# A change to a kernel

A Trainium2 kernel in raw Bass. Each change is traced through the code before it is run; then its result is given, and at the end why.

## The inputs

From the reference program:

~~~python
kernel_name = 'mk_prb_d1_jaxref_r8_7fc496'
~~~

The reference program's inputs, by name, type and shape:

~~~text
L0_attn_x: float32 [16, 256, 256]
L0_attn_Wq: float32 [256, 256]
L0_attn_Wkv: float32 [256, 64]
L0_attn_Wk: float32 [64, 256]
L0_attn_Wv: float32 [64, 256]
L0_attn_Wo: float32 [256, 256]
L0_ffn_gate_W_packed: int32 [2048, 128]
L0_ffn_gate_scales: float32 [2048, 8]
L0_ffn_up_W_packed: int32 [2048, 128]
L0_ffn_up_scales: float32 [2048, 8]
L0_ffn_down_W_packed: int32 [256, 1024]
L0_ffn_down_scales: float32 [256, 64]
~~~

## The kernel

This version passes the check below. Parts that the changes do not touch are left out, as marked.

~~~python
import numpy as np
import concourse.bass as bass
import concourse.mybir as mybir
from concourse.alu_op_type import AluOpType as ALU
from contextlib import ExitStack
ACT = mybir.ActivationFunctionType
F32, F16, U16, I32 = mybir.dt.float32, mybir.dt.float16, mybir.dt.uint16, mybir.dt.int32
P = 128
B, S, D = 16, 256, 256
H, HD = 16, 16
L = 64
WINDOW, PERSIST = 128, 16
MLP, BLOCK = 2048, 32
TT = S // P
KT = D // P
STEPS = 16
CHUNKS = MLP // (2 * P)
IN_FLIGHT = 3
KEPT = 8
PAIRS = 3
PROBS = 5
SPREAD = 3
EPS = 1e-5
UP = 256.0
DOWN = 1.0 / UP
MLP_UP = 64.0
MLP_DOWN = 1.0 / MLP_UP
VALUE_UP = 2.0 ** 14 * MLP_UP
MASKED = -1e30
GELU_CUBE = 0.044715
GELU_SLOPE = 0.7978845608028654
GATE, UPW, DOWNW = range(3)
# ... lines 33 to 35 left out
def column_of(step):
    half, slot = divmod(step, 8)
    return 8 * half + 2 * (slot % 4) + slot // 4
STEP = [(n % 4 // 2, n // 4 * 2 + n % 2) for n in range(2 * STEPS)] + [divmod(n, STEPS) for n in range(2 * STEPS, STEPS * B)]
SLOTS = STEPS * B + 4
LAG, END = 32, 247
START = [round(LAG + h * (END - LAG) / (STEPS * B - 1)) for h in range(STEPS * B)]
LATENT = [START[STEPS * b] - 14 for b in range(B)]
QUERIES, KEYS, VALUES = 2, 5, 7
# ... lines 45 to 50 left out
TOKENS = token_slots()
def heads_of(n):
    return [h for h in range(STEPS * B) if START[h] == n]
def last_head(b):
    return START[STEPS * b + STEPS - 1]
def used(slots, n):
    return sum(s < n for s in slots)
def last_step(b):
    return max(n for n in range(STEPS * B) if STEP[n][0] == b)
def layer(nc, x, wq, wkv, wk, wv, wo, packed, scales, out):
    ctx = ExitStack()
    with ctx:
        def sb(name, shape, dtype=F32):
            return ctx.enter_context(nc.sbuf_tensor(name, shape, dtype))
        def bank(name):
            return ctx.enter_context(nc.psum_tensor(name, [P, 512], F32))
        def sem(name):
            return ctx.enter_context(nc.semaphore(name))
        ident = sb("ident", [P, P])
# ... lines 70 to 82 left out
        A_WQ, A_WKV, A_WK, A_WV, A_WO, A_END = 0, 512, 768, 1024, 1280, 1792
# ... lines 84 to 98 left out
        spread = sb("spread", [P, 2 * S])
# ... lines 100 to 103 left out
        inter = sb("inter", [P, 3, S])
        i_hi = sb("i_hi", [P, 4, S], F16)
        i_lo = sb("i_lo", [P, 4, S], F16)
        ffn = sb("ffn", [P, 3, TT * D])
        o_sb = sb("o_sb", [P, TT * D])
        pk = sb("pk", [P, IN_FLIGHT, 3 * S], I32)
        sc = sb("sc", [P, IN_FLIGHT, 3 * S])
        sc_rows, give = sc[0:SPREAD * P // 16, SPREAD - 1, :], spread[0:SPREAD * P // 16, 0:SPREAD * P]
        moved = sb("moved", [P, 2, 3 * S], I32)
        value = sb("value", [P, 2, 3 * S], U16)
        wf = sb("wf", [P, 2, 2, 3 * S])
        w_hi = sb("w_hi", [P, CHUNKS, 2, 3, S], F16)
        w_lo = sb("w_lo", [P, CHUNKS, 2, 3, S], F16)
        q_dram = nc.dram_tensor("q_rows", [2, P, 4, 2 * S], F16, kind="Internal").ap()
        k_dram = nc.dram_tensor("k_rows", [2, P, 4, 2 * S], F16, kind="Internal").ap()
# ... lines 119 to 121 left out
        so = ctx.enter_context(nc.psum_tensor("so", [P, 1024], F32))
        sc_ps, o_ps = so[:, 0:512], so[:, 512:1024]
        m = bank("m")
        aw_loaded, aw_hi_done, aw_ready = [sem(f"aw_loaded{lot}") for lot in range(3)], sem("aw_hi_done"), sem("aw_ready")
        pk_loaded = [sem(f"pk_loaded{c}") for c in range(CHUNKS)]
        sc_rows_loaded, sc_spread, give_ready = sem("sc_rows_loaded"), sem("sc_spread"), sem("give_ready")
        decode, value_ready = sem("decode"), sem("value_ready")
        w_float = [sem(f"w_float{c}") for c in range(CHUNKS)]
        w_hi_done, w_ready = sem("w_hi_done"), sem("w_ready")
        const_step, const_ready = sem("const_step"), sem("const_ready")
        zero_ready, padded = sem("zero_ready"), sem("padded")
# ... lines 133 to 146 left out
        pv_done, o_normed = sem("pv_done"), sem("o_normed")
        o_hi_done, o_split, wo_done = sem("o_hi_done"), sem("o_split"), sem("wo_done")
        gu_done, sq_done, poly_done = sem("gu_done"), sem("sq_done"), sem("poly_done")
        gelu_first = sem("gelu_first")
        th_done, gelu_done, inter_done = sem("th_done"), sem("gelu_done"), sem("inter_done")
        i_hi_first, i_hi_done, i_split, down_done = sem("i_hi_first"), sem("i_hi_done"), sem("i_split"), sem("down_done")
        ffn_done, out_ready, out_stored = sem("ffn_done"), sem("out_ready"), sem("out_stored")
# ... lines 154 to 159 left out
        def _(sp):
            def load_tokens(b):
                if b > 1:
                    sp.wait_ge(xn_ready, TT * (b - 1))
                sp.dma_start(x_in[:, b % 2, :, :], x_tok[b]).then_inc(x_loaded[b % 2], 16)
            def load_chunk(c):
                if c >= IN_FLIGHT:
                    sp.wait_ge(w_float[c - IN_FLIGHT], 1)
                sp.dma_start(pk[:, c % IN_FLIGHT, :], packed[:, c, :]).then_inc(pk_loaded[c], 16)
                if c < SPREAD:
                    return
                sp.dma_start(sc[:, c % IN_FLIGHT, :],
                             scales[:, c:c + 1, :].to_broadcast([P // 16, 16, 3 * S])).then_inc(pk_loaded[c], 16)
            def store_queries(b):
                sp.wait_ge(q_split, b + 1)
                sp.dma_start(q_dram[b % 2].rearrange("p (twice c) n -> p twice (c n)", twice=2),
                             q_pieces[:, :].rearrange("p (one c) t s -> p one (c t s)", one=1).to_broadcast([P, 2, 4 * S])).then_inc(q_rows_stored, 16)
            def store_keys(b):
                sp.wait_ge(k_split, b + 1)
# ... lines 179 to 205 left out
            def store_out(b):
                sp.wait_ge(out_ready, b + 1)
                sp.dma_start(out_tok[b], o_sb[:, :].rearrange("p (t d) -> p t d", t=TT)).then_inc(out_stored, 16)
            def slot(n):
                for h in heads_of(n - 1):
                    if h % 2 == 1:
                        transpose_pair(h // 2)
                if n in (4, 7, 11):
                    load_chunk({4: 5, 7: 6, 11: 7}[n])
                for b in range(B):
                    if b > 1 and n == TOKENS[b - 2] + 2:
                        load_tokens(b)
                    if n == {0: 24, 1: 35, 2: 40}.get(b, STEPS * b + 5):
                        load_residual(b)
                    if n == LATENT[b] + QUERIES + 3:
                        store_queries(b)
                    if n == LATENT[b] + KEYS + 2:
                        store_keys(b)
                    if n == LATENT[b] + QUERIES + 5:
                        load_queries(b)
                    if n == LATENT[b] + KEYS + 4:
                        load_keys(b)
                    if b < B - 1 and n == last_head(b) + 13:
                        store_out(b)
            load_tokens(0)
            for c in range(SPREAD):
                sp.dma_start(sc_rows[P // 16 * c:P // 16 * c + P // 16, :], scales[:, c, :]).then_inc(sc_rows_loaded, 16)
            load_chunk(0)
            load_chunk(1)
            load_tokens(1)
            load_chunk(2)
            sp.dma_start(aw[:, A_WKV:A_WK].rearrange("p (t c n) -> p t c n", t=KT, c=2),
                         wkv.rearrange("(p t c) n -> p t c n", t=KT, c=1).to_broadcast([P, KT, 2, L])).then_inc(aw_loaded[0], 16)
            sp.dma_start(aw[:, A_WQ:A_WKV].rearrange("p (t n) -> p t n", t=KT),
                         wq.rearrange("(p t) n -> p t n", t=KT)).then_inc(aw_loaded[0], 16)
# ... lines 241 to 253 left out
        def _(pool):
# ... lines 255 to 263 left out
            def intermediate_lo(n):
                if n < 2 * STEPS:
                    pool.wait_ge(i_hi_first, n + 1)
                else:
                    pool.wait_ge(i_hi_done, n - 2 * STEPS + 1)
                nc.gpsimd.tensor_tensor(i_lo[:, n % 4, :], inter[:, n % 3, :], i_hi[:, n % 4, :],
                                        ALU.subtract).then_inc(i_split, 1)
            def pieces_lo(h):
                pool.wait_ge(p_hi_done, h + 1)
                pair = p_pieces[:, h // 2 % PAIRS, h % 2]
                nc.gpsimd.tensor_tensor(pair[:, 3 * P:], probs[:, h % PROBS, :], pair[:, 0:3 * P],
                                        ALU.subtract).then_inc(p_split, 1)
# ... lines 276 to 281 left out
            def attention_lo(b):
# ... lines 283 to 285 left out
                nc.gpsimd.tensor_tensor(o_lo[:, :, :].rearrange("p t s -> p (t s)"), o_norm[:, :],
                                        o_hi[:, :, :].rearrange("p t s -> p (t s)"), ALU.subtract).then_inc(o_split, 1)
            def slot(n):
                if 3 <= n < STEPS * B + 3:
                    intermediate_lo(n - 3)
                for h in heads_of(n - 1):
                    pieces_lo(h)
                for b in range(B):
                    if n == last_head(b) + 2:
                        widen(b)
                    if n == last_head(b) + (6 if b == B - 1 else 7):
                        attention_lo(b)
                for b in range(2, B):
                    if n == TOKENS[b] - 2:
                        inverse_deviation(b)
                        norm_tokens(b, 0)
                    if n == TOKENS[b] - 1:
                        norm_tokens(b, 1)
            nc.gpsimd.memset(zero[:, :], 0.0).then_inc(zero_ready, 1)
            nc.gpsimd.memset(ident[:, :], 0.0).then_inc(const_step, 1)
            nc.gpsimd.memset(minus_half[:, :], -0.5).then_inc(const_step, 1)
            nc.gpsimd.memset(mask[:, :], 0.0).then_inc(const_step, 1)
            pool.wait_ge(const_step, 3)
            nc.gpsimd.affine_select(out=ident[:, :], in_=ident[:, :], compare_op=ALU.not_equal, fill=1.0, base=0,
                                    pattern=[[-1, P]], channel_multiplier=1).then_inc(const_ready, 1)
            pool.wait_ge(const_ready, 1)
            nc.gpsimd.tensor_copy(give[:, :].rearrange("k (j r) -> k j r", r=16),
                                  ident[0:SPREAD * P // 16, 0:SPREAD * P // 16].rearrange("k (j one) -> k j one", one=1).to_broadcast([SPREAD * P // 16, SPREAD * P // 16, 16])).then_inc(give_ready, 1)
            for c0 in (0, 2 * P):
                nc.gpsimd.affine_select(out=mask[:, c0:c0 + P], in_=mask[:, c0:c0 + P], compare_op=ALU.is_ge,
                                        fill=MASKED, base=0, pattern=[[-1, P]], channel_multiplier=1).then_inc(const_ready, 1)
# ... lines 317 to 328 left out
        def _(act):
            def hi_piece(dst, src, scale, done):
                nc.scalar.activation(dst, src, ACT.Copy, scale=scale).then_inc(done, 1)
            def weights_hi(c):
                act.wait_ge(w_float[c], 1)
                hi_piece(w_hi[:, c].rearrange("p a m n -> p (a m n)"), wf[:, c % 2].rearrange("p a n -> p (a n)"), 1.0, w_hi_done)
            def weights_of_attention(part, loads, c0, c1):
                act.wait_ge(aw_loaded[part], 16 * loads)
                hi_piece(aw_hi[:, c0:c1], aw[:, c0:c1], UP, aw_hi_done)
            def tokens_hi(b):
                if b > 2:
                    act.wait_ge(gu_done, last_step(b - 3) + 1)
                    act.wait_ge(q_done, b - 2)
                act.wait_ge(x_transposed, b + 1)
                hi_piece(xT_hi[:, b % 3], m[:, :].rearrange("p (t s) -> p t s", t=KT), 1.0, x_hi_done)
# ... lines 344 to 374 left out
            def exponentials(h):
                b, i = divmod(h, STEPS)
                c = column_of(i)
                if i == 0 and b > 1:
                    act.wait_ge(recip_done, b - 1)
                for t, (c0, c1) in enumerate(((0, P), (P, 3 * P))):
                    act.wait_ge(max_done, 2 * h + t + 1)
                    op = nc.scalar.activation(probs[:, h % PROBS, c0:c1], probs[:, h % PROBS, c0:c1], ACT.Exp, bias=nmax[:, h % 4, t:t + 1],
                                              scale=-1.0, accum_out=rowsum[:, b % 2, t, c:c + 1])
                op.then_inc(exp_done, 1)
# ... lines 385 to 389 left out
            def gelus(n):
                act.wait_ge(gu_done, n + 1)
                nc.scalar.activation(chain[:, n % 3, :], gu[n % 3][:, 0:S], ACT.Gelu_apprx_tanh, scale=MLP_DOWN).then_inc(gelu_first, 1)
            def squares(n):
                act.wait_ge(gu_done, n + 1)
                nc.scalar.activation(chain[:, n % 3, :], gu[n % 3][:, 0:S], ACT.Square,
                                     scale=GELU_CUBE ** 0.5 * MLP_DOWN).then_inc(sq_done, 1)
            def tanhs(n):
                act.wait_ge(poly_done, n - 2 * STEPS + 1)
                nc.scalar.activation(chain[:, n % 3, :], chain[:, n % 3, :], ACT.Tanh, scale=GELU_SLOPE * MLP_DOWN).then_inc(th_done, 1)
            def intermediate_hi(n):
                if n > 3:
                    act.wait_ge(down_done, n - 3)
                act.wait_ge(inter_done, n + 1)
                nc.scalar.activation(i_hi[:, n % 4, :], inter[:, n % 3, :], ACT.Copy).then_inc(i_hi_first, 1)
            def slot(n):
                for b in range(B):
                    if n == last_head(b) + 4:
                        keep_spread(b)
                    if n == last_head(b) + (6 if b == B - 1 else 7):
                        attention_hi(b)
                    if b > 0 and n == TOKENS[b] + 1:
                        tokens_hi(b)
                    if n == LATENT[b] + 1:
                        latent_hi(b)
                    if n == LATENT[b] + QUERIES + 2:
                        queries_hi(b)
                    if n == LATENT[b] + KEYS + 1:
                        keys_hi(b)
                    if n in (LATENT[b] + VALUES + 1, LATENT[b] + VALUES + 2):
                        values_hi(b, n - LATENT[b] - VALUES - 1)
                heads = heads_of(n)
                for h in heads[:1]:
                    exponentials(h)
                if 2 * STEPS < n <= STEPS * B:
                    tanhs(n - 1)
                if n % 4 == 2 and n // 4 + 2 < CHUNKS:
                    weights_hi(n // 4 + 2)
                if n < 2 * STEPS:
                    gelus(n)
                elif n < STEPS * B:
                    squares(n)
                if 2 <= n < 2 * STEPS + 2:
                    intermediate_hi(n - 2)
                for h in heads[:1]:
                    pieces_hi(h)
                for h in heads[1:]:
                    exponentials(h)
                    pieces_hi(h)
                if n == 4:
                    weights_of_attention(0, 2, 0, A_WK)
                if n == 5:
                    weights_of_attention(1, 2, A_WK, A_WO)
                if n == 24:
                    weights_of_attention(2, 1, A_WO, A_END)
# ... lines 445 to 451 left out
                                              zero[rows, :].to_broadcast([64, H // 4 * S]), ACT.Copy)
                op.then_inc(zeroed, 1)
            tokens_hi(0)
            weights_hi(0)
            weights_hi(1)
            for n in range(SLOTS):
                slot(n)
        @block.vector
        def _(dve):
            def shifted(c):
                dve.wait_ge(pk_loaded[c], 16 if c < SPREAD else 16 * 2)
                if c > 0:
                    dve.wait_ge(value_ready, c)
                for nibble, left in ((0, 28), (1, 24)):
                    op = nc.vector.tensor_scalar(moved[:, nibble, :], pk[:, c % IN_FLIGHT, :], left, 3,
                                                 ALU.logical_shift_left, ALU.arith_shift_right)
                op.then_inc(decode, 1)
            def valued(c):
                if c > 0:
                    dve.wait_ge(w_float[c - 1], 1)
                dve.wait_ge(decode, c + 1)
                upper = moved[:, :, :].bitcast(U16).rearrange("p a (n two) -> p a n two", two=2)[:, :, :, 1]
                nc.vector.tensor_scalar(value[:, :, :], upper, 0x8E00, None, ALU.bitwise_and).then_inc(value_ready, 1)
            def scaled(c):
                if c > 1:
                    dve.wait_ge(w_ready, c - 1)
                dve.wait_ge(value_ready, c + 1)
                if c < SPREAD:
                    dve.wait_ge(sc_spread, c + 1)
                    row = so[:, 0:3 * S].rearrange("p (one n) -> p one n", one=1)
                else:
                    row = sc[:, c % IN_FLIGHT:c % IN_FLIGHT + 1, :]
                nc.vector.scalar_tensor_tensor(out=wf[:, c % 2], in0=value[:, :, :].bitcast(F16), scalar=VALUE_UP,
                                               in1=row.to_broadcast([P, 2, 3 * S]),
                                               op0=ALU.mult, op1=ALU.mult).then_inc(w_float[c], 1)
            def lo_piece(dst, src, hi, scale, done):
                nc.vector.scalar_tensor_tensor(out=dst, in0=src, scalar=scale, in1=hi,
                                               op0=ALU.mult, op1=ALU.subtract).then_inc(done, 1)
            def weights_lo(c):
                dve.wait_ge(w_hi_done, c + 1)
                nc.vector.tensor_tensor(w_lo[:, c].rearrange("p a m n -> p (a m n)"),
                                        wf[:, c % 2].rearrange("p a n -> p (a n)"),
                                        w_hi[:, c].rearrange("p a m n -> p (a m n)"), ALU.subtract).then_inc(w_ready, 1)
            def weights_of_attention(part, c0, c1):
                dve.wait_ge(aw_hi_done, part + 1)
                lo_piece(aw_lo[:, c0:c1], aw[:, c0:c1], aw_hi[:, c0:c1], UP, aw_ready)
            def stats(b):
                dve.wait_ge(x_loaded[b % 2], 16 * (b // 2 + 1))
                for t in range(TT):
                    op = nc.vector.bn_stats(bn[:, t, :], x_in[:, b % 2, t, :])
                op.then_inc(bn_done, 1)
            def moments(b):
                dve.wait_ge(bn_done, b + 1)
                if b > 0:
                    dve.wait_ge(xn_ready, TT * b)
                for t in range(TT):
                    op = nc.vector.bn_aggr(mv[:, t, :], bn[:, t, :])
                op.then_inc(aggr_done, 1)
                dve.wait_ge(aggr_done, b + 1)
                nc.vector.tensor_scalar(nm[:, :], mv[:, :, 0], -1.0, None, ALU.mult).then_inc(stats_ready, 1)
                nc.vector.tensor_scalar(ve[:, :], mv[:, :, 1], EPS, None, ALU.add).then_inc(stats_ready, 1)
            def tokens_lo(b):
                dve.wait_ge(x_hi_done, b + 1)
                lo_piece(xT_lo[:, b % 3], m[:, :].rearrange("p (t s) -> p t s", t=KT), xT_hi[:, b % 3], 1.0, x_split)
# ... lines 516 to 521 left out
            def keys_lo(b):
                dve.wait_ge(k_hi_done, b + 1)
                lo_piece(k_pieces[:, 1], m[:, :].rearrange("p (t s) -> p t s", t=2), k_pieces[:, 0], DOWN, k_split)
            def values_lo(b):
                dve.wait_ge(v_hi_done, 2 * (b + 1))
                for odd in range(2):
                    lo_piece(v_pad[:, 1, b % 2, :, odd:H:2, HD * odd:HD * odd + HD],
                             m[:, :].rearrange("p (t h d) -> p t h d", t=TT, d=HD)[:, :, odd:H:2, :],
                             v_pad[:, 0, b % 2, :, odd:H:2, HD * odd:HD * odd + HD], DOWN, v_split)
# ... lines 531 to 541 left out
            def add_ffn(b):
                dve.wait_ge(down_done, last_step(b) + 1)
                dve.wait_ge(res_loaded, 16 * (b + 1))
                if b > 2:
                    dve.wait_ge(out_ready, b - 2)
                sums = r_ps if b == 1 else acc
                nc.vector.scalar_tensor_tensor(out=ffn[:, b % 3, :], in0=sums[:, :], scalar=MLP_DOWN,
                                               in1=x_res[:, :, :].rearrange("p t d -> p (t d)"),
                                               op0=ALU.mult, op1=ALU.add).then_inc(ffn_done, 1)
            def add_attention(b):
                if b > 0:
                    dve.wait_ge(out_stored, 16 * b)
                dve.wait_ge(wo_done, TT * (b + 1))
                dve.wait_ge(ffn_done, b + 1)
                nc.vector.scalar_tensor_tensor(out=o_sb[:, :], in0=r_ps[:, :], scalar=DOWN, in1=ffn[:, b % 3, :],
                                               op0=ALU.mult, op1=ALU.add).then_inc(out_ready, 1)
            def add_attention_first(b):
                dve.wait_ge(wo_done, TT * (b + 1))
                dve.wait_ge(res_loaded, 16 * (b + 1))
                dve.wait_ge(out_ready, b - 2)
                nc.vector.scalar_tensor_tensor(out=ffn[:, b % 3, :], in0=r_ps[:, :], scalar=DOWN,
                                               in1=x_res[:, :, :].rearrange("p t d -> p (t d)"),
                                               op0=ALU.mult, op1=ALU.add).then_inc(ffn_done, 1)
            def add_ffn_last(b):
                dve.wait_ge(ffn_done, b + 1)
                dve.wait_ge(out_stored, 16 * b)
                dve.wait_ge(down_done, STEPS * (b + 1))
                for t in range(TT):
                    cols = slice(D * t, D * t + D)
                    nc.vector.scalar_tensor_tensor(out=o_sb[:, cols], in0=acc[:, cols], scalar=MLP_DOWN, in1=ffn[:, b % 3, cols],
                                                   op0=ALU.mult, op1=ALU.add).then_inc(out_ready, 1)
            def maximum(h, t):
                if t == 0:
                    if h > 3:
                        dve.wait_ge(exp_done, h - 3)
                    if h >= PROBS:
                        dve.wait_ge(p_split, h - PROBS + 1)
                    dve.wait_ge(scores_done, h + 1)
                c0, c1 = ((0, P), (P, 3 * P))[t]
                nc.vector.tensor_tensor_reduce(out=probs[:, h % PROBS, c0:c1], in0=sc_ps[:, c0:c1], in1=mask[:, c0:c1],
                                               scale=-1.0 / HD ** 0.5, scalar=3e38, op0=ALU.add, op1=ALU.min,
                                               accum_out=nmax[:, h % 4, t:t + 1]).then_inc(max_done, 1)
            def polynomial(n):
                dve.wait_ge(sq_done, n - 2 * STEPS + 1)
                nc.vector.scalar_tensor_tensor(out=chain[:, n % 3, :], in0=chain[:, n % 3, :], scalar=1.0,
                                               in1=gu[n % 3][:, 0:S], op0=ALU.add, op1=ALU.mult).then_inc(poly_done, 1)
            def twice_gelu(n):
                dve.wait_ge(th_done, n - 2 * STEPS + 1)
                nc.vector.scalar_tensor_tensor(out=chain[:, n % 3, :], in0=chain[:, n % 3, :], scalar=1.0,
                                               in1=gu[n % 3][:, 0:S], op0=ALU.add, op1=ALU.mult).then_inc(gelu_done, 1)
            def gated(n):
                if n > 2:
                    dve.wait_ge(i_split, n - 2)
                if n < 2 * STEPS:
                    dve.wait_ge(gelu_first, n + 1)
                    scale = MLP_DOWN
                else:
                    dve.wait_ge(gelu_done, n - 2 * STEPS + 1)
                    scale = 0.5 * MLP_DOWN * MLP_DOWN
                nc.vector.scalar_tensor_tensor(out=inter[:, n % 3, :], in0=chain[:, n % 3, :], scalar=scale,
                                               in1=gu[n % 3][:, S:2 * S], op0=ALU.mult, op1=ALU.mult).then_inc(inter_done, 1)
            def intermediate_hi(n):
                dve.wait_ge(down_done, n - 3)
                dve.wait_ge(inter_done, n + 1)
                nc.vector.tensor_copy(i_hi[:, n % 4, :], inter[:, n % 3, :]).then_inc(i_hi_done, 1)
            def slot(n):
                heads = heads_of(n)
                for b in range(B - 1):
                    if n == {0: 34, 1: 38}.get(b, STEPS * (b + 1) + 4):
                        add_ffn(b)
                c = n // 4 + 2
                if c < CHUNKS:
                    if n % 4 == 0:
                        valued(c)
                    if n % 4 == 1:
                        scaled(c)
                    if n % 4 == 2 and c + 1 < CHUNKS:
                        shifted(c + 1)
                for h in heads[:1]:
                    maximum(h, 0)
                if 2 * STEPS + 2 <= n < STEPS * B + 2:
                    twice_gelu(n - 2)
                for h in heads[:1]:
                    maximum(h, 1)
                if 2 * STEPS < n <= STEPS * B:
                    polynomial(n - 1)
                if 2 <= n < STEPS * B + 2:
                    gated(n - 2)
# ... lines 630 to 632 left out
                for b in range(B):
# ... lines 634 to 638 left out
                        add_attention(b)
                    if b == B - 1 and n == last_head(b) + 8:
                        add_attention_first(b)
                    if b > 0 and n == TOKENS[b] + 1:
                        tokens_lo(b)
                    if b > 1:
                        if n == TOKENS[b] - 4:
# ... lines 646 to 653 left out
                        keys_lo(b)
                    if n == LATENT[b] + VALUES + 2:
                        values_lo(b)
                if n == 0:
                    weights_lo(1)
                if n % 4 == 3 and c < CHUNKS:
                    weights_lo(c)
                if n == 5:
                    weights_of_attention(0, 0, A_WK)
                if n == 6:
# ... lines 664 to 671 left out
            shifted(0)
            valued(0)
            scaled(0)
            tokens_lo(0)
            stats(1)
            moments(1)
            shifted(1)
            weights_lo(0)
            valued(1)
            scaled(1)
            shifted(2)
            dve.wait_ge(const_ready, 4)
            for n in range(SLOTS):
                slot(n)
            add_ffn_last(B - 1)
        @block.tensor
        def _(pe):
            def product(out_, terms, begin=True, end=True, loose=False):
                for j, (w, moving) in enumerate(terms):
                    op = nc.tensor.matmul(out_, w, moving, start=begin and j == 0, stop=end and j == len(terms) - 1,
                                          skip_group_check=loose)
                return op
# ... lines 694 to 696 left out
            def xT(b, t):
                return xT_hi[:, b % 3, t, :], xT_lo[:, b % 3, t, :]
            def aws(c0, c1):
                return aw_hi[:, c0:c1], aw_lo[:, c0:c1]
            def m_free(n):
                for done, uses in ((x_split, used(TOKENS, n)), (lat_split, used(LATENT, n)), (q_split, used(LATENT, n - QUERIES)),
                                   (k_split, used(LATENT, n - KEYS)), (v_split, 2 * used(LATENT, n - VALUES))):
                    if uses > 0:
                        pe.wait_ge(done, uses)
            def spread_scales(c):
                pe.wait_ge(sc_rows_loaded, 16 * SPREAD)
                if c > 0:
                    pe.wait_ge(w_float[c - 1], 1)
                for c0, c1 in ((0, 512), (512, 3 * S)):
                    op = nc.tensor.matmul(so[:, c0:c1], give[:, P * c:P * c + P], sc_rows[:, c0:c1], start=True, stop=True)
                op.then_inc(sc_spread, 1)
            def transpose_tokens(b):
                pe.wait_ge(xn_ready, TT * (b + 1))
                m_free(TOKENS[b])
                for t in range(KT):
                    for tt in range(TT):
                        op = nc.tensor.transpose(m[:, S * t + P * tt:S * t + P * tt + P], xn[:, tt, t:D:KT], ident[:, :])
                op.then_inc(x_transposed, 1)
# ... lines 720 to 741 left out
            def values(b):
                m_free(LATENT[b] + VALUES)
                for tt in range(TT):
                    op = product(m[:, D * tt:D * tt + D], [(lat[:, P * tt:P * tt + P], w) for w in aws(A_WV, A_WO)])
                op.then_inc(v_done, 1)
            def scores(h):
                b, i = divmod(h, STEPS)
                if i == 0:
                    pe.wait_ge(q_loaded, 16 * (b + 1))
                    pe.wait_ge(k_loaded, 32 * (b + 1))
                if h > 0:
                    pe.wait_ge(max_done, 2 * h)
                t, g, o = head_of(i) // 8, head_of(i) % 8 // 2, head_of(i) % 2
                cols = slice(S * t, S * t + S)
                q, k = q_stack[:, b % 2, g, cols], k_stack[:, b % 2, o, g, cols]
                product(sc_ps[:, 0:P], [(q[:, 0:P], k[:, 0:P])])
                product(sc_ps[:, P:3 * P], [(q[:, P:S], k[:, 0:S])]).then_inc(scores_done, 1)
            def gate_up(n):
                b, i = STEP[n]
                if i == 0:
                    pe.wait_ge(x_split, b + 1)
                if b < 2:
                    pe.wait_ge(w_hi_done, i // 2 + 1)
                if n > 2:
                    pe.wait_ge(inter_done, n - 2)
                cols = slice(P * (i % 2), P * (i % 2) + P)
                for which in (GATE, UPW):
                    product(gu[n % 3][:, S * which:S * which + S],
                            [(w_hi[:, i // 2, t, which, cols], x_piece) for t in range(KT) for x_piece in xT(b, t)],
                            begin=which == GATE, end=False, loose=True)
                if b < 2:
                    pe.wait_ge(w_ready, i // 2 + 1)
                for which in (GATE, UPW):
                    op = product(gu[n % 3][:, S * which:S * which + S],
                                 [(w_lo[:, i // 2, t, which, cols], xT(b, t)[0]) for t in range(KT)],
                                 begin=False, end=True, loose=True)
                op.then_inc(gu_done, 1)
            def down(n):
                b, i = STEP[n]
                if i == 0 and b > 1:
                    pe.wait_ge(ffn_done, 1 if b == 2 else b)
                pe.wait_ge(i_split, n + 1)
                sums = r_ps if b == 1 else acc
                w = w_hi[:, i // 2, i % 2, DOWNW, :], w_lo[:, i // 2, i % 2, DOWNW, :]
                for tt in range(TT):
                    hidden = i_hi[:, n % 4, P * tt:P * tt + P], i_lo[:, n % 4, P * tt:P * tt + P]
                    op = product(sums[:, D * tt:D * tt + D], pieces(hidden, w), begin=i == 0 and tt == 0,
                                 end=i == STEPS - 1, loose=True)
                op.then_inc(down_done, 1)
# ... lines 791 to 831 left out
            def attention_of(n):
                for done in range(B):
                    tail = done == B - 1
                    if n == last_head(done) + 3:
                        spread_sums(done)
                    for part in range(4):
                        if n == START[STEPS * done + 4 * part + 3] + (4 if tail and part == 3 else 5):
                            attend(4 * done + part)
                    for tt in range(TT):
                        if n == last_head(done) + (7 if tail else 10 + tt):
                            project(done, tt)
            def slot(n):
                heads = heads_of(n)
                for h in heads[:1]:
                    scores(h)
                if n < STEPS * B:
                    gate_up(n)
                else:
                    attention_of(n)
                for h in heads[1:]:
                    scores(h)
                if 4 <= n < STEPS * B + 4:
                    down(n - 4)
                if n == 1:
                    spread_scales(2)
                if n < STEPS * B:
                    attention_of(n)
                for b in range(B):
                    if b > 0 and n == TOKENS[b]:
                        transpose_tokens(b)
                    if n == LATENT[b]:
                        latent(b)
                    if n in (LATENT[b] + QUERIES, LATENT[b] + QUERIES + 1):
                        queries(b, n - LATENT[b] - QUERIES)
                    if n == LATENT[b] + KEYS:
                        keys(b)
                    if n == LATENT[b] + VALUES:
                        values(b)
            pe.wait_ge(const_ready, 1)
            pe.wait_ge(give_ready, 1)
            spread_scales(0)
            transpose_tokens(0)
            spread_scales(1)
            for n in range(SLOTS):
                slot(n)
def kernel(**inputs):
# ... lines 878 to 885 left out
    packed = _np.stack([by_byte(a["ffn_gate_W_packed"]), by_byte(a["ffn_up_W_packed"]), by_unit(a["ffn_down_W_packed"])], axis=2)
    scales = _np.stack([by_byte(a["ffn_gate_scales"]), by_byte(a["ffn_up_scales"]), by_unit(a["ffn_down_scales"])], axis=2)
# ... lines 888 to 893 left out
    aps = [nc.dram_tensor(k, v.shape, mybir.dt.from_np(v.dtype), kind="ExternalInput").ap() for k, v in arrays.items()]
    out = nc.dram_tensor("out", (B, S, D), F32, kind="ExternalOutput").ap()
# ... lines 896 to 898 left out
~~~

## The check

Each version is built for the chip and then run in the instruction-level simulator with its race detector on. The run must end, and the outputs must be finite and agree with the reference within bounds. A version can fail by a data race, a semaphore race, a deadlock, NaN or inf, wrong values, a read of memory that it has not written, or a refusal by the build. The simulator fills memory that was never written with NaN and refuses most reads of bytes that still belong to an earlier tile.

## Change 1, to the kernel above

~~~diff
--- before.py
+++ after.py
@@ -19,7 +19,7 @@
 KEPT = 8
 PAIRS = 3
 PROBS = 5
-SPREAD = 3
+FIRST_PART = 512
 EPS = 1e-5
 UP = 256.0
 DOWN = 1.0 / UP
@@ -38,6 +38,7 @@
     return 8 * half + 2 * (slot % 4) + slot // 4
 STEP = [(n % 4 // 2, n // 4 * 2 + n % 2) for n in range(2 * STEPS)] + [divmod(n, STEPS) for n in range(2 * STEPS, STEPS * B)]
 SLOTS = STEPS * B + 4
+LATE = STEPS * B - 5
 LAG, END = 32, 247
 START = [round(LAG + h * (END - LAG) / (STEPS * B - 1)) for h in range(STEPS * B)]
 LATENT = [START[STEPS * b] - 14 for b in range(B)]
@@ -53,6 +54,8 @@
     return [h for h in range(STEPS * B) if START[h] == n]
 def last_head(b):
     return START[STEPS * b + STEPS - 1]
+def stage_columns(s):
+    return (0, 0, FIRST_PART) if s == 0 else (0, FIRST_PART, 3 * S) if s == 1 else (s - 1, 0, 3 * S)
 def used(slots, n):
     return sum(s < n for s in slots)
 def last_step(b):
@@ -108,7 +111,7 @@
         o_sb = sb("o_sb", [P, TT * D])
         pk = sb("pk", [P, IN_FLIGHT, 3 * S], I32)
         sc = sb("sc", [P, IN_FLIGHT, 3 * S])
-        sc_rows, give = sc[0:SPREAD * P // 16, SPREAD - 1, :], spread[0:SPREAD * P // 16, 0:SPREAD * P]
+        sc_rows, give = sc[0:P // 16, 0, :], spread[0:P // 16, 0:P]
         moved = sb("moved", [P, 2, 3 * S], I32)
         value = sb("value", [P, 2, 3 * S], U16)
         wf = sb("wf", [P, 2, 2, 3 * S])
@@ -123,10 +126,10 @@
         sc_ps, o_ps = so[:, 0:512], so[:, 512:1024]
         m = bank("m")
         aw_loaded, aw_hi_done, aw_ready = [sem(f"aw_loaded{lot}") for lot in range(3)], sem("aw_hi_done"), sem("aw_ready")
-        pk_loaded = [sem(f"pk_loaded{c}") for c in range(CHUNKS)]
+        pk_loaded = [sem(f"pk_loaded{s}") for s in range(CHUNKS + 1)]
         sc_rows_loaded, sc_spread, give_ready = sem("sc_rows_loaded"), sem("sc_spread"), sem("give_ready")
         decode, value_ready = sem("decode"), sem("value_ready")
-        w_float = [sem(f"w_float{c}") for c in range(CHUNKS)]
+        w_float = [sem(f"w_float{s}") for s in range(CHUNKS + 1)]
         w_hi_done, w_ready = sem("w_hi_done"), sem("w_ready")
         const_step, const_ready = sem("const_step"), sem("const_ready")
         zero_ready, padded = sem("zero_ready"), sem("padded")
@@ -147,7 +150,7 @@
         pv_done, o_normed = sem("pv_done"), sem("o_normed")
         o_hi_done, o_split, wo_done = sem("o_hi_done"), sem("o_split"), sem("wo_done")
         gu_done, sq_done, poly_done = sem("gu_done"), sem("sq_done"), sem("poly_done")
-        gelu_first = sem("gelu_first")
+        gelu_first, i_last = sem("gelu_first"), sem("i_last")
         th_done, gelu_done, inter_done = sem("th_done"), sem("gelu_done"), sem("inter_done")
         i_hi_first, i_hi_done, i_split, down_done = sem("i_hi_first"), sem("i_hi_done"), sem("i_split"), sem("down_done")
         ffn_done, out_ready, out_stored = sem("ffn_done"), sem("out_ready"), sem("out_stored")
@@ -164,12 +167,13 @@
                 sp.dma_start(x_in[:, b % 2, :, :], x_tok[b]).then_inc(x_loaded[b % 2], 16)
             def load_chunk(c):
                 if c >= IN_FLIGHT:
-                    sp.wait_ge(w_float[c - IN_FLIGHT], 1)
-                sp.dma_start(pk[:, c % IN_FLIGHT, :], packed[:, c, :]).then_inc(pk_loaded[c], 16)
-                if c < SPREAD:
-                    return
+                    sp.wait_ge(w_float[c - IN_FLIGHT + 1], 1)
+                sp.dma_start(pk[:, c % IN_FLIGHT, :], packed[:, c, :]).then_inc(pk_loaded[c + 1], 16)
                 sp.dma_start(sc[:, c % IN_FLIGHT, :],
-                             scales[:, c:c + 1, :].to_broadcast([P // 16, 16, 3 * S])).then_inc(pk_loaded[c], 16)
+                             scales[:, c:c + 1, :].to_broadcast([P // 16, 16, 3 * S])).then_inc(pk_loaded[c + 1], 16)
+            def load_first(s):
+                _, c0, c1 = stage_columns(s)
+                sp.dma_start(pk[:, 0, c0:c1], packed[:, 0, c0:c1]).then_inc(pk_loaded[s], 16)
             def store_queries(b):
                 sp.wait_ge(q_split, b + 1)
                 sp.dma_start(q_dram[b % 2].rearrange("p (twice c) n -> p twice (c n)", twice=2),
@@ -228,11 +232,11 @@
                     if b < B - 1 and n == last_head(b) + 13:
                         store_out(b)
             load_tokens(0)
-            for c in range(SPREAD):
-                sp.dma_start(sc_rows[P // 16 * c:P // 16 * c + P // 16, :], scales[:, c, :]).then_inc(sc_rows_loaded, 16)
-            load_chunk(0)
+            sp.dma_start(sc_rows, scales[:, 0, :]).then_inc(sc_rows_loaded, 16)
+            load_first(0)
+            load_tokens(1)
+            load_first(1)
             load_chunk(1)
-            load_tokens(1)
             load_chunk(2)
             sp.dma_start(aw[:, A_WKV:A_WK].rearrange("p (t c n) -> p t c n", t=KT, c=2),
                          wkv.rearrange("(p t c) n -> p t c n", t=KT, c=1).to_broadcast([P, KT, 2, L])).then_inc(aw_loaded[0], 16)
@@ -286,7 +290,7 @@
                 nc.gpsimd.tensor_tensor(o_lo[:, :, :].rearrange("p t s -> p (t s)"), o_norm[:, :],
                                         o_hi[:, :, :].rearrange("p t s -> p (t s)"), ALU.subtract).then_inc(o_split, 1)
             def slot(n):
-                if 3 <= n < STEPS * B + 3:
+                if 3 <= n < STEPS * B + 2:
                     intermediate_lo(n - 3)
                 for h in heads_of(n - 1):
                     pieces_lo(h)
@@ -309,8 +313,8 @@
             nc.gpsimd.affine_select(out=ident[:, :], in_=ident[:, :], compare_op=ALU.not_equal, fill=1.0, base=0,
                                     pattern=[[-1, P]], channel_multiplier=1).then_inc(const_ready, 1)
             pool.wait_ge(const_ready, 1)
-            nc.gpsimd.tensor_copy(give[:, :].rearrange("k (j r) -> k j r", r=16),
-                                  ident[0:SPREAD * P // 16, 0:SPREAD * P // 16].rearrange("k (j one) -> k j one", one=1).to_broadcast([SPREAD * P // 16, SPREAD * P // 16, 16])).then_inc(give_ready, 1)
+            nc.gpsimd.tensor_copy(give.rearrange("k (j r) -> k j r", r=16),
+                                  ident[0:P // 16, 0:P // 16].rearrange("k (j one) -> k j one", one=1).to_broadcast([P // 16, P // 16, 16])).then_inc(give_ready, 1)
             for c0 in (0, 2 * P):
                 nc.gpsimd.affine_select(out=mask[:, c0:c0 + P], in_=mask[:, c0:c0 + P], compare_op=ALU.is_ge,
                                         fill=MASKED, base=0, pattern=[[-1, P]], channel_multiplier=1).then_inc(const_ready, 1)
@@ -329,9 +333,10 @@
         def _(act):
             def hi_piece(dst, src, scale, done):
                 nc.scalar.activation(dst, src, ACT.Copy, scale=scale).then_inc(done, 1)
-            def weights_hi(c):
-                act.wait_ge(w_float[c], 1)
-                hi_piece(w_hi[:, c].rearrange("p a m n -> p (a m n)"), wf[:, c % 2].rearrange("p a n -> p (a n)"), 1.0, w_hi_done)
+            def weights_hi(s):
+                c, c0, c1 = stage_columns(s)
+                act.wait_ge(w_float[s], 1)
+                hi_piece(w_hi[:, c].rearrange("p a m n -> p a (m n)")[:, :, c0:c1], wf[:, c % 2, :, c0:c1], 1.0, w_hi_done)
             def weights_of_attention(part, loads, c0, c1):
                 act.wait_ge(aw_loaded[part], 16 * loads)
                 hi_piece(aw_hi[:, c0:c1], aw[:, c0:c1], UP, aw_hi_done)
@@ -408,7 +413,7 @@
                         keep_spread(b)
                     if n == last_head(b) + (6 if b == B - 1 else 7):
                         attention_hi(b)
-                    if b > 0 and n == TOKENS[b] + 1:
+                    if b > 1 and n == TOKENS[b] + 1:
                         tokens_hi(b)
                     if n == LATENT[b] + 1:
                         latent_hi(b)
@@ -421,14 +426,17 @@
                 heads = heads_of(n)
                 for h in heads[:1]:
                     exponentials(h)
-                if 2 * STEPS < n <= STEPS * B:
+                if 2 * STEPS < n <= LATE:
                     tanhs(n - 1)
                 if n % 4 == 2 and n // 4 + 2 < CHUNKS:
-                    weights_hi(n // 4 + 2)
-                if n < 2 * STEPS:
+                    weights_hi(n // 4 + 3)
+                if n < 2 * STEPS or LATE <= n < STEPS * B:
                     gelus(n)
-                elif n < STEPS * B:
+                elif n < LATE:
                     squares(n)
+                if n == 0:
+                    tokens_hi(1)
+                    weights_hi(2)
                 if 2 <= n < 2 * STEPS + 2:
                     intermediate_hi(n - 2)
                 for h in heads[:1]:
@@ -458,40 +466,43 @@
                 slot(n)
         @block.vector
         def _(dve):
-            def shifted(c):
-                dve.wait_ge(pk_loaded[c], 16 if c < SPREAD else 16 * 2)
-                if c > 0:
-                    dve.wait_ge(value_ready, c)
+            def shifted(s):
+                c, c0, c1 = stage_columns(s)
+                dve.wait_ge(pk_loaded[s], 16 if c == 0 else 16 * 2)
+                if s > 0:
+                    dve.wait_ge(value_ready, s)
                 for nibble, left in ((0, 28), (1, 24)):
-                    op = nc.vector.tensor_scalar(moved[:, nibble, :], pk[:, c % IN_FLIGHT, :], left, 3,
+                    op = nc.vector.tensor_scalar(moved[:, nibble, c0:c1], pk[:, c % IN_FLIGHT, c0:c1], left, 3,
                                                  ALU.logical_shift_left, ALU.arith_shift_right)
                 op.then_inc(decode, 1)
-            def valued(c):
-                if c > 0:
-                    dve.wait_ge(w_float[c - 1], 1)
-                dve.wait_ge(decode, c + 1)
-                upper = moved[:, :, :].bitcast(U16).rearrange("p a (n two) -> p a n two", two=2)[:, :, :, 1]
-                nc.vector.tensor_scalar(value[:, :, :], upper, 0x8E00, None, ALU.bitwise_and).then_inc(value_ready, 1)
-            def scaled(c):
+            def valued(s):
+                c, c0, c1 = stage_columns(s)
+                if s > 0:
+                    dve.wait_ge(w_float[s - 1], 1)
+                dve.wait_ge(decode, s + 1)
+                upper = moved[:, :, :].bitcast(U16).rearrange("p a (n two) -> p a n two", two=2)[:, :, c0:c1, 1]
+                nc.vector.tensor_scalar(value[:, :, c0:c1], upper, 0x8E00, None, ALU.bitwise_and).then_inc(value_ready, 1)
+            def scaled(s):
+                c, c0, c1 = stage_columns(s)
                 if c > 1:
-                    dve.wait_ge(w_ready, c - 1)
-                dve.wait_ge(value_ready, c + 1)
-                if c < SPREAD:
-                    dve.wait_ge(sc_spread, c + 1)
-                    row = so[:, 0:3 * S].rearrange("p (one n) -> p one n", one=1)
+                    dve.wait_ge(w_ready, s - 1)
+                dve.wait_ge(value_ready, s + 1)
+                if c == 0:
+                    dve.wait_ge(sc_spread, s + 1)
+                    row = so[:, c0:c1].rearrange("p (one n) -> p one n", one=1)
                 else:
                     row = sc[:, c % IN_FLIGHT:c % IN_FLIGHT + 1, :]
-                nc.vector.scalar_tensor_tensor(out=wf[:, c % 2], in0=value[:, :, :].bitcast(F16), scalar=VALUE_UP,
-                                               in1=row.to_broadcast([P, 2, 3 * S]),
-                                               op0=ALU.mult, op1=ALU.mult).then_inc(w_float[c], 1)
+                nc.vector.scalar_tensor_tensor(out=wf[:, c % 2, :, c0:c1], in0=value[:, :, c0:c1].bitcast(F16), scalar=VALUE_UP,
+                                               in1=row.to_broadcast([P, 2, c1 - c0]),
+                                               op0=ALU.mult, op1=ALU.mult).then_inc(w_float[s], 1)
             def lo_piece(dst, src, hi, scale, done):
                 nc.vector.scalar_tensor_tensor(out=dst, in0=src, scalar=scale, in1=hi,
                                                op0=ALU.mult, op1=ALU.subtract).then_inc(done, 1)
-            def weights_lo(c):
-                dve.wait_ge(w_hi_done, c + 1)
-                nc.vector.tensor_tensor(w_lo[:, c].rearrange("p a m n -> p (a m n)"),
-                                        wf[:, c % 2].rearrange("p a n -> p (a n)"),
-                                        w_hi[:, c].rearrange("p a m n -> p (a m n)"), ALU.subtract).then_inc(w_ready, 1)
+            def weights_lo(s):
+                c, c0, c1 = stage_columns(s)
+                dve.wait_ge(w_hi_done, s + 1)
+                nc.vector.tensor_tensor(w_lo[:, c].rearrange("p a m n -> p a (m n)")[:, :, c0:c1], wf[:, c % 2, :, c0:c1],
+                                        w_hi[:, c].rearrange("p a m n -> p a (m n)")[:, :, c0:c1], ALU.subtract).then_inc(w_ready, 1)
             def weights_of_attention(part, c0, c1):
                 dve.wait_ge(aw_hi_done, part + 1)
                 lo_piece(aw_lo[:, c0:c1], aw[:, c0:c1], aw_hi[:, c0:c1], UP, aw_ready)
@@ -595,6 +606,9 @@
                 if n < 2 * STEPS:
                     dve.wait_ge(gelu_first, n + 1)
                     scale = MLP_DOWN
+                elif n >= LATE:
+                    dve.wait_ge(gelu_first, 2 * STEPS + n - LATE + 1)
+                    scale = MLP_DOWN
                 else:
                     dve.wait_ge(gelu_done, n - 2 * STEPS + 1)
                     scale = 0.5 * MLP_DOWN * MLP_DOWN
@@ -604,26 +618,29 @@
                 dve.wait_ge(down_done, n - 3)
                 dve.wait_ge(inter_done, n + 1)
                 nc.vector.tensor_copy(i_hi[:, n % 4, :], inter[:, n % 3, :]).then_inc(i_hi_done, 1)
+            def last_lo(n):
+                dve.wait_ge(i_hi_done, n - 2 * STEPS + 1)
+                nc.vector.tensor_tensor(i_lo[:, n % 4, :], inter[:, n % 3, :], i_hi[:, n % 4, :], ALU.subtract).then_inc(i_last, 1)
             def slot(n):
                 heads = heads_of(n)
                 for b in range(B - 1):
                     if n == {0: 34, 1: 38}.get(b, STEPS * (b + 1) + 4):
                         add_ffn(b)
-                c = n // 4 + 2
-                if c < CHUNKS:
+                s = n // 4 + 3
+                if s <= CHUNKS:
                     if n % 4 == 0:
-                        valued(c)
+                        valued(s)
                     if n % 4 == 1:
-                        scaled(c)
-                    if n % 4 == 2 and c + 1 < CHUNKS:
-                        shifted(c + 1)
+                        scaled(s)
+                    if n % 4 == 2 and s < CHUNKS:
+                        shifted(s + 1)
                 for h in heads[:1]:
                     maximum(h, 0)
-                if 2 * STEPS + 2 <= n < STEPS * B + 2:
+                if 2 * STEPS + 2 <= n < LATE + 2:
                     twice_gelu(n - 2)
                 for h in heads[:1]:
                     maximum(h, 1)
-                if 2 * STEPS < n <= STEPS * B:
+                if 2 * STEPS < n <= LATE:
                     polynomial(n - 1)
                 if 2 <= n < STEPS * B + 2:
                     gated(n - 2)
@@ -639,7 +656,7 @@
                         add_attention(b)
                     if b == B - 1 and n == last_head(b) + 8:
                         add_attention_first(b)
-                    if b > 0 and n == TOKENS[b] + 1:
+                    if b > 1 and n == TOKENS[b] + 1:
                         tokens_lo(b)
                     if b > 1:
                         if n == TOKENS[b] - 4:
@@ -654,10 +671,8 @@
                         keys_lo(b)
                     if n == LATENT[b] + VALUES + 2:
                         values_lo(b)
-                if n == 0:
-                    weights_lo(1)
-                if n % 4 == 3 and c < CHUNKS:
-                    weights_lo(c)
+                if n % 4 == 3 and s <= CHUNKS:
+                    weights_lo(s)
                 if n == 5:
                     weights_of_attention(0, 0, A_WK)
                 if n == 6:
@@ -672,17 +687,24 @@
             shifted(0)
             valued(0)
             scaled(0)
+            stats(1)
             tokens_lo(0)
-            stats(1)
             moments(1)
+            weights_lo(0)
             shifted(1)
-            weights_lo(0)
             valued(1)
             scaled(1)
             shifted(2)
+            valued(2)
+            tokens_lo(1)
+            scaled(2)
+            weights_lo(1)
+            shifted(3)
+            weights_lo(2)
             dve.wait_ge(const_ready, 4)
             for n in range(SLOTS):
                 slot(n)
+            last_lo(STEPS * B - 1)
             add_ffn_last(B - 1)
         @block.tensor
         def _(pe):
@@ -703,13 +725,9 @@
                                    (k_split, used(LATENT, n - KEYS)), (v_split, 2 * used(LATENT, n - VALUES))):
                     if uses > 0:
                         pe.wait_ge(done, uses)
-            def spread_scales(c):
-                pe.wait_ge(sc_rows_loaded, 16 * SPREAD)
-                if c > 0:
-                    pe.wait_ge(w_float[c - 1], 1)
-                for c0, c1 in ((0, 512), (512, 3 * S)):
-                    op = nc.tensor.matmul(so[:, c0:c1], give[:, P * c:P * c + P], sc_rows[:, c0:c1], start=True, stop=True)
-                op.then_inc(sc_spread, 1)
+            def spread_scales(s):
+                _, c0, c1 = stage_columns(s)
+                nc.tensor.matmul(so[:, c0:c1], give, sc_rows[:, c0:c1], start=True, stop=True).then_inc(sc_spread, 1)
             def transpose_tokens(b):
                 pe.wait_ge(xn_ready, TT * (b + 1))
                 m_free(TOKENS[b])
@@ -761,7 +779,7 @@
                 if i == 0:
                     pe.wait_ge(x_split, b + 1)
                 if b < 2:
-                    pe.wait_ge(w_hi_done, i // 2 + 1)
+                    pe.wait_ge(w_hi_done, i // 2 + 2 if i > 1 else 1)
                 if n > 2:
                     pe.wait_ge(inter_done, n - 2)
                 cols = slice(P * (i % 2), P * (i % 2) + P)
@@ -770,7 +788,7 @@
                             [(w_hi[:, i // 2, t, which, cols], x_piece) for t in range(KT) for x_piece in xT(b, t)],
                             begin=which == GATE, end=False, loose=True)
                 if b < 2:
-                    pe.wait_ge(w_ready, i // 2 + 1)
+                    pe.wait_ge(w_ready, i // 2 + 2 if i > 1 else 1)
                 for which in (GATE, UPW):
                     op = product(gu[n % 3][:, S * which:S * which + S],
                                  [(w_lo[:, i // 2, t, which, cols], xT(b, t)[0]) for t in range(KT)],
@@ -780,7 +798,12 @@
                 b, i = STEP[n]
                 if i == 0 and b > 1:
                     pe.wait_ge(ffn_done, 1 if b == 2 else b)
-                pe.wait_ge(i_split, n + 1)
+                if n < STEPS * B - 1:
+                    pe.wait_ge(i_split, n + 1)
+                else:
+                    pe.wait_ge(i_last, 1)
+                if b < 2:
+                    pe.wait_ge(w_ready, i // 2 + 2)
                 sums = r_ps if b == 1 else acc
                 w = w_hi[:, i // 2, i % 2, DOWNW, :], w_lo[:, i // 2, i % 2, DOWNW, :]
                 for tt in range(TT):
@@ -852,8 +875,6 @@
                     scores(h)
                 if 4 <= n < STEPS * B + 4:
                     down(n - 4)
-                if n == 1:
-                    spread_scales(2)
                 if n < STEPS * B:
                     attention_of(n)
                 for b in range(B):
@@ -869,6 +890,7 @@
                         values(b)
             pe.wait_ge(const_ready, 1)
             pe.wait_ge(give_ready, 1)
+            pe.wait_ge(sc_rows_loaded, 16)
             spread_scales(0)
             transpose_tokens(0)
             spread_scales(1)
~~~

### Trace

1. Hunks in order.
   - `SPREAD` goes; `FIRST_PART = 512`, `LATE = 251` and `stage_columns` arrive.
   - `sc_rows` and `give` shrink to 8 partitions; `sc_rows` moves to `sc` slot 0.
   - `pk_loaded` and `w_float` become 9 stage semaphores; `i_last` is new.
   - SP: `load_chunk` indices shift; `load_first` and a new prologue order.
   - Pool: `intermediate_lo` stops at 254; the `give` copy is smaller.
   - ACT: staged `weights_hi`; `tokens_hi(1)` and `weights_hi(2)` go to slot 0; `gelus` return for n >= 251.
   - DVE: staged decode, new prologue, late branch in `gated`, `last_lo`.
   - PE: one matmul per `spread_scales`, new weight waits in `gate_up` and `down`.

2. Stage map. `CHUNKS` = 8. Stage 0 is chunk 0 columns 0:512, stage 1 is chunk 0 columns 512:768, and stages 2 to 8 are chunks 1 to 7. `w_hi` is [P, 8, 2, 3, 256], so (m n) columns 0:512 are GATE and UPW, and 512:768 is DOWNW. The `p a (m n)` view matches `wf[:, c % 2, :, c0:c1]` at [P,2,512], [P,2,256] and [P,2,768].

3. Loads. Stages 0 and 1 get one DMA each, and `shifted` waits 16. Stage s >= 2 gets two DMAs on `pk_loaded[c + 1]`, and `shifted` waits 32. `load_chunk(3)` overwrites `pk` and `sc` slot 0 after `w_float[1]`. Could PE still read `sc_rows` there? `scaled(1)` waits `sc_spread` 2, so both matmuls are finished. `load_chunk(4)` waits `w_float[2]` (chunk 1), and `load_chunk(7)` waits `w_float[5]` (chunk 4): each is the slot's last user. The calls for chunks 3 and 4 are in left-out lines.

4. Scale spread. `give` is [8,128] from `ident[0:8, 0:8]` repeated 16 times; `sc_rows` is [8, n]. Outputs are `so[:, 0:512]` and `so[:, 512:768]`, one bank each. The removed wait on `w_float[c - 1]` protected a shared destination. Now `spread_scales(1)` writes the second bank while `scaled(0)` reads the first, so neither bytes nor bank coincide. The DMA wait of 16 comes once before both. The removed `spread_scales(2)` has no consumer, since chunk 2 takes its scales from `sc[:, 2]`. `scores(0)` at slot 32 reuses `so` after `gate_up` waits on `w_ready`, which lie behind `scaled(1)`.

5. Decode buffers. `shifted(s)` waits `value_ready` s, protecting `moved`. `valued(s)` waits `w_float[s - 1]`, protecting `value`. `scaled(3)` writes `wf[0]` after `w_ready` 2, meaning stages 0 and 1 are both subtracted. `scaled(4)` writes `wf[1]` after `w_ready` 3, stage 2. `scaled(2)` is the first writer of `wf[1]`. Each `weights_lo` waits for the ACT piece, so ACT's read of `wf` is covered as well.

6. Coverage. The DVE prologue completes stages 0, 1, 2 and shifts 3. Slot 0 runs `valued(3)`, slot 1 `scaled(3)`, slot 2 `shifted(4)`, slot 3 `weights_lo(3)`. A middle trip, slots 8 to 11, handles 5 and shifts 6. The last, slots 20 to 23, handles 8, with `shifted(8)` at slot 18. ACT runs 0 and 1 before the loop, 2 in slot 0, then 3, 4, ..., 8 at slots 2, 6, ..., 22. `w_hi_done` and `w_ready` both end at 9, in stage order.

7. Can the new prologue deadlock? DVE stops in `tokens_lo(1)` until `x_hi_done` is 2. ACT reaches `tokens_hi(1)` after `weights_hi(1)` and `gelus(0)`. Those need `scaled(1)` and `gu_done` 1. `gate_up(0)` needs `x_split` 1, `w_hi_done` 1 and `w_ready` 1, all supplied by DVE before `tokens_lo(1)`. `tokens_hi(1)` also needs `transpose_tokens(1)`. `token_slots` is left out, but `gate_up(2)` has `STEP[2]` = (1, 0) and waits `x_split` 2 at slot 2 ahead of that slot's transpose, so the passing code implies `TOKENS[1]` <= 1. `gate_up(1)` needs only stage 0 and no `inter_done`. `xn_ready` 4 rests on `moments(1)`, also issued earlier; the `norm_tokens` call itself is not printed. The chain has no cycle.

8. The rest of the prologue: `scaled(2)` releases `weights_hi(2)`, and `weights_lo(2)` waits `w_hi_done` 3. `weights_lo(1)` waits 2. ACT needs nothing later from DVE to supply either. Moving `stats(1)` before `tokens_lo(0)` adds only the wait for `x_loaded[1]`, which SP issues unconditionally. `xT_hi[1]` has no earlier user, and bank `m` passes ACT to DVE through `x_hi_done`.

9. PE weight waits. i = 0, 1 wait 1, enough for GATE and UPW of chunk 0. i = 2 waits 3, stage 2; i = 15 waits 9. `down` with i = 0 or 1 waits `w_ready` 2, which covers DOWNW of both `w_lo` and `w_hi`, because `weights_lo(1)` follows `w_hi_done` 2. For b >= 2, PE has already passed `w_ready` 9.

10. Late gelu. `squares`, `polynomial`, `tanhs` and `twice_gelu` each cover 32..250: ACT slot 251 still runs `tanhs(250)`, DVE slot 252 still runs `twice_gelu(250)`. `gated(250)` waits `gelu_done` 219 = 250 - 32 + 1. `gated(251)` waits `gelu_first` 32 + 0 + 1 = 33, the first late increment; `gated(255)` waits 37, the last. All increments come from ACT. `chain[2]` at 251 was last read by `gated(248)`, which `gate_up(251)` waits for as `inter_done` 249. Chain holds gelu(x), the gu right half carries 64, and `MLP_DOWN` restores unity, so the values keep their scale.

11. Last step. Pool ends with `intermediate_lo(254)`, `i_split` 255, matching `down(254)`. `gated(255)` needs only 253. `last_lo(255)` waits `i_hi_done` 224 = steps 32..255. That stands behind `intermediate_hi(255)`, which waited `down_done` 252, so `down(251)` has left `i_lo[3]` and Pool's write of it is ordered too. The `intermediate_hi` call sits in left-out lines that the diff leaves alone.

12. Could `last_lo`, issued after DVE's whole loop, wait on something behind `down(255)`? PE's attention ends with `project` at 247 + 7 = 254. `add_ffn(14)` at 244 needs `down_done` 240, and `add_attention_first` at 255 needs projections. `add_ffn_last`, needing 256, follows `last_lo`. No loop forms.

13. Legality. `last_lo` subtracts SBUF operands starting at partition 0. `scaled` has one PSUM input. The matmuls stay within 512 columns. Same-width `bitcast` on a column slice changes no offsets. Memory shrinks nowhere that matters and grows by nothing large.

14. Forecast: no fault follows from the printed lines. The riskiest access is PE's early read of chunk 0's partially converted weights together with DVE's stop at `tokens_lo(1)`. It is closed by `pe.wait_ge(w_ready, i // 2 + 2)` in `down` and by `weights_lo(0)` standing before `tokens_lo(1)`. The version should pass.

Verdict before the run: it passes the check (chance of passing: 90 in 100).

### Result

The version passed the check. It also gave the right result on a Trainium2 chip.

## Why change 1 passed

A near version deadlocked:

~~~text
DeadlockException: Deadlock detected!
simulate(): machine quiescent with 32 timeline(s) still parked — deadlock:
  core 0 I-2023: parked on SemWait { wait: SyncWait { sync_type: semaphore, id: 121, ant_name: Some("w_float2"), wait_mode: sem_ge_imm, wait_value: Some(1), wait_reg: None }, receive_overhead_ns: 8 }
  core 0 I-5306: parked on SemWait { wait: SyncWait { sync_type: semaphore, id: 143, ant_name: Some("x_hi_done"), wait_mode: sem_ge_imm, wait_value: Some(2), wait_reg: None }, receive_overhead_ns: 7 }
[cut]
~~~

From that version to this one:

~~~diff
--- before.py
+++ after.py
@@ -414,5 +414,5 @@
                     if n == last_head(b) + (6 if b == B - 1 else 7):
                         attention_hi(b)
-                    if b > 0 and n == TOKENS[b] + 1:
+                    if b > 1 and n == TOKENS[b] + 1:
                         tokens_hi(b)
                     if n == LATENT[b] + 1:
@@ -435,4 +435,7 @@
                 elif n < LATE:
                     squares(n)
+                if n == 0:
+                    tokens_hi(1)
+                    weights_hi(2)
                 if 2 <= n < 2 * STEPS + 2:
                     intermediate_hi(n - 2)
@@ -458,6 +461,6 @@
                 op.then_inc(zeroed, 1)
             tokens_hi(0)
-            for s in range(3):
-                weights_hi(s)
+            weights_hi(0)
+            weights_hi(1)
             for n in range(SLOTS):
                 slot(n)
~~~

The tightest place is the start-up handshake between ACT and DVE. DVE now runs `tokens_lo(1)`, which waits for `x_hi_done` 2, before `scaled(2)`, the only increment of `w_float[2]`. ACT must therefore issue `tokens_hi(1)` before `weights_hi(2)`, and slot 0 does so, with `weights_hi(2)` directly after `tokens_hi(1)`.

The near version ran `weights_hi(s)` for all three stages before its slots and left `tokens_hi(1)` at `TOKENS[1] + 1`. ACT then waited for `w_float2` >= 1 while DVE waited for `x_hi_done` >= 2. The printed part of the message shows these two waits. That the two instructions belong to ACT and DVE follows from the code, since the message names no engine.

The waits ahead of `tokens_hi(1)` also close. `gelus(0)` needs `gate_up(0)`, whose `w_ready` 1 comes from `weights_lo(0)`, issued before `tokens_lo(1)`. The transpose for batch 1 comes no later than PE slot 1: `gate_up(2)` waits for `x_split` 2 ahead of slot 2's transpose. PE's `gate_up(1)` needs only stage 0.

The deciding rule comes from the code: an engine's stream stops at an unmet wait, so the increment that another engine needs must not stand behind it if that other engine must satisfy this wait and itself waits for the increment first.

The trace in hindsight. The forecast was right. Step 7 decided it: it places `tokens_hi(1)` after `weights_hi(1)` and `gelus(0)` and shows each of their needs met before DVE stops. Step 8 adds that `scaled(2)` releases `weights_hi(2)`. One detail of step 7 is false: it says that DVE supplies all three needs of `gate_up(0)`, but `w_hi_done` 1 comes from ACT's own `weights_hi(0)`, which waits only for `w_float[0]`, so the conclusion stands. The other steps hold. Step 14 names `down`'s weight wait and the place of `weights_lo(0)` as what closes the risk, and leaves out the order of `tokens_hi(1)` before `weights_hi(2)`, which the near version's run shows to be decisive. Steps 3, 7 and 11 rest partly on unprinted calls of `load_chunk`, `norm_tokens` and `intermediate_hi`, and step 7 infers the bound on `TOKENS[1]`; the pass settles that these raise no deadlock in the simulator.

To carry over. When a wait is hoisted into one engine's prologue, list the increments issued after it there, and check that the engine that must satisfy the wait does not itself wait for one of them first.
